# Graph convolutions, a recurrent scan over nodes and gated two-layer graph experts

A Trainium2 kernel in raw Bass, and a series of changes to it. Each change is traced through the code, then its result is given.

The kernel is one block with a program for each engine, ordered against one another by named semaphores that count upward. The vector engine builds one-hot edge tiles for 25 windows of 50 columns, the tensor engine multiplies them into edge counts and weights in PSUM banks 0 to 3, and the scalar engine copies each window out while the first feature product runs in bank 4. Two normalised graph convolutions follow in 12 chunks over four rotating banks: matmul, then a column scale on the vector engine, then a bias and ReLU on the scalar engine. A loop of 1250 recurrent steps, two to a trip, passes gates between tensor, vector, scalar and Pool engines. After that come a graph layer with normalisation and four experts whose operands are split into a high and a low half.

## The inputs

The reference program's inputs, by name, type and shape:

~~~text
x: float32 [1250, 512]
src: int32 [20000]
dst: int32 [20000]
edge_weight: float32 [20000]
L0_gnn_W1: float32 [512, 512]
L0_gnn_b1: float32 [512]
L0_gnn_W2: float32 [512, 512]
L0_gnn_b2: float32 [512]
L0_gnn_W_ih: float32 [1536, 512]
L0_gnn_W_hh: float32 [1536, 512]
L0_gnn_b_ih: float32 [1536]
L0_gnn_b_hh: float32 [1536]
L0_gnn_W_fc: float32 [512, 512]
L0_gnn_b_fc: float32 [512]
L1_gnn_W1: float32 [512, 512]
L1_gnn_b1: float32 [512]
L1_gnn_gamma: float32 [512]
L1_gnn_beta: float32 [512]
L1_gnn_W2: float32 [512, 512]
L1_gnn_b2: float32 [512]
L2_gnn_gate_W: float32 [512, 4]
L2_gnn_gate_b: float32 [4]
L2_gnn_Wl: float32 [4, 2, 512, 512]
L2_gnn_bl: float32 [4, 2, 512]
L2_gnn_Wr: float32 [4, 2, 512, 512]
L3_gnn_W: float32 [512, 512]
~~~

## The kernel

This version passes the check below. Parts that the changes do not touch are left out, as marked.

~~~python
from contextlib import ExitStack
import concourse.bass as bass
from concourse import mybir
ACT = mybir.ActivationFunctionType
ALU = mybir.AluOpType
AX = mybir.AxisListType
F32 = mybir.dt.float32
F16 = mybir.dt.float16
BF16 = mybir.dt.bfloat16
I32 = mybir.dt.int32
N, D, E = 1250, 512, 20000
P = 128
NP, NT = 125, 10
KT = D // P
EP, ET = 125, 160
EH = ET // 2
WD = 50
NW = N // WD
NCH = [(0, 417), (417, 834), (834, 1250)]
NE = 4
LN_EPS = 1e-5
HS = 4096.0
XS = 2.0 ** 10
US = 2.0 ** -15
EXACT = 2048.0
L2_STEPS = 35
WSLOT = KT * D
HOT = 1254
COPIES = 16
H1 = NW // 2
def layout(nc, io):
    ctx = ExitStack()
    with ctx:
        def sb(name, shape, dt=F32):
            return ctx.enter_context(nc.sbuf_tensor(name, shape, dt))
        def sem(name):
            return ctx.enter_context(nc.semaphore(name))
# ... lines 38 to 44 left out
        psum = ctx.enter_context(nc.psum_tensor("psum", [P, 8, 512], F32))
# ... lines 46 to 55 left out
        def weight(ap):
            return ap.rearrange("p (k n) -> p k n", k=KT)
        def wslot(i):
            return weight(ws[:, i * WSLOT:(i + 1) * WSLOT])
# ... lines 60 to 133 left out
        d_cnt = nc.dram_tensor("edge_counts", [NT, NP, N], F32, kind="Internal").ap()
        d_wt = nc.dram_tensor("edge_weights", [NT, NP, N], F32, kind="Internal").ap()
        d_adj = nc.dram_tensor("adj_rows", [NT, NP, N], F32, kind="Internal").ap()
        d_invdeg = nc.dram_tensor("invdeg", [P, N], F32, kind="Internal").ap()
        sems = {}
        def s(name):
            if name not in sems:
                sems[name] = sem(name)
            return sems[name]
        block = ctx.enter_context(nc.Block())
        def w_rows(dst_ap, src):
            return dst_ap, src.rearrange("(k p) n -> p k n", p=P)
        def tiles(ap):
            return ap.rearrange("t p n -> p t n")
        @block.sync
        def _(sp):
            for a, name in enumerate(("src", "dst")):
                sp.dma_start(e_int[0:EH, a], io[name].rearrange("(q h e) -> q h e", h=2, e=EP)).then_inc(s("edges_in"), 16)
            sp.dma_start(e_stage[0:EH, 2], io["edge_weight"].rearrange("(q h e) -> q h e", h=2, e=EP)).then_inc(s("edges_in"), 16)
            sp.dma_start(r1[:], io["xT"].rearrange("(k p) n -> p k n", p=P)).then_inc(s("xcols_in"), 16)
            sp.dma_start(*w_rows(wslot(0), io["W1"])).then_inc(s("w1_in"), 16)
            sp.dma_start(*w_rows(wslot(1), io["W2"])).then_inc(s("w2_in"), 16)
# ... lines 156 to 160 left out
            for q in range(NW // 5):
                sp.wait_ge(s("win_counts"), 5 * q + 5)
                columns = slice(5 * q * WD, (5 * q + 5) * WD)
                sp.dma_start(tiles(d_cnt)[:, :, columns], adj_v[0:NP, :, columns]).then_inc(s(f"cnt_out{5 * q // (NW - 5)}"), 16)
            sp.wait_ge(s("win_weights"), NW)
            sp.dma_start(tiles(d_wt), wt_v[0:NP]).then_inc(s("wt_out"), 16)
            sp.wait_ge(s("invdeg_ready"), 1)
            sp.dma_start(d_invdeg, invdeg_row).then_inc(s("invdeg_out"), 16)
            sp.wait_ge(s("tr_stored"), 3 * NT)
# ... lines 170 to 179 left out
            sp.wait_ge(s("adj_out"), 16)
            sp.dma_start(adj_v[0:NP], tiles(d_adj)).then_inc(s("adj_in"), 16)
            sp.wait_ge(s("pre_done"), 12)
            sp.dma_start(*w_rows(wslot(0), io["W_ihT"][:, 2 * D:3 * D])).then_inc(s("wih_in2"), 16)
# ... lines 184 to 195 left out
            def l2_weights(e, layer):
                for m, name in enumerate((f"Wl{layer}", f"Wr{layer}")):
                    sp.dma_start(wslot(m), io[name][bass.ds(e, 1)].rearrange("e (k p) n -> p (e k) n", p=P)).then_inc(s(f"ew{layer}_in"), 16)
            sp.wait_ge(s("l1h2_done"), NT)
            sp.wait_ge(s("cnt_ready"), NT)
            l2_weights(0, 0)
            with sp.Fori(0, NE) as e:
                sp.wait_ge(s("ew0_split"), e + 1)
                l2_weights(e, 1)
                sp.wait_ge(s("eadd"), e * NT)
                sp.dma_start(l2_bias, io["bl1"][bass.ds(e, 1)].rearrange("e d -> (e d)").partition_broadcast(P)).then_inc(s("eb_in"), 16)
                sp.wait_ge(s("ew1_split"), e + 1)
                l2_weights(sp.snap((e + 1) % NE), 0)
# ... lines 209 to 211 left out
            sp.wait_ge(s("wt_out"), 16)
            sp.dma_start(adj_v[0:NP], tiles(d_wt)).then_inc(s("wt_in"), 16)
            for t in range(NT):
                sp.wait_ge(s("final_ln"), t + 1)
# ... lines 216 to 218 left out
        def _(pool):
            pool.memset(ident[:], 0.0).then_inc(s("ident0"), 1)
            pool.memset(ones[:], 1.0).then_inc(s("const"), 1)
            pool.memset(zero_b, 0.0).then_inc(s("const"), 1)
            pool.memset(minus_half[:], -0.5).then_inc(s("const"), 1)
            pool.memset(big[:, N * 12:], 0.0).then_inc(s("const"), 1)
            pool.memset(src_hot[:, :, N:N + 1], 1.0).then_inc(s("const"), 1)
            pool.memset(src_hot[:, :, N + 1:HOT], 0.0).then_inc(s("const"), 1)
            pool.wait_ge(s("ident0"), 1)
            pool.affine_select(out=ident[:], in_=ident[:], compare_op=ALU.not_equal, fill=1.0, base=0,
                               pattern=[[-1, P]], channel_multiplier=1).then_inc(s("const"), 1)
            small = dict(allow_small_or_imprecise_dtypes=True)
            pool.iota(iota16, [[1, HOT]], base=0, channel_multiplier=0, **small).then_inc(s("const"), 1)
            pool.iota(pair_no[:, 0], [[1, EH]], base=1, channel_multiplier=0, **small).then_inc(s("const"), 1)
            pool.iota(pair_no[:, 1], [[-1, EH]], base=EH, channel_multiplier=0, **small).then_inc(s("const"), 1)
            pool.iota(w_lim, [[WD, 2]], base=0, channel_multiplier=WD, **small).then_inc(s("const"), 1)
            pool.wait_ge(s("deg1_col"), 1)
            pool.tensor_tensor(inv_col[0:NP], inv_col[0:NP], minus_half[0:NP, 0:1].to_broadcast([NP, NT]), ALU.pow).then_inc(s("inv_col_ready"), 1)
            pool.wait_ge(s("top_part"), 1)
            pool.partition_all_reduce(wmax[:, 7:8], wmax[:, 6:7], P, bass.bass_isa.ReduceOp.max).then_inc(s("top_all"), 1)
            for c in range(2):
                pool.sem_inc(s(f"gru_kept{c}"), 2)
            with pool.Fori(0, N // 2) as i:
                for u in range(2):
                    t = 2 * i + u
                    for c in range(2):
# ... lines 245 to 247 left out
                        pool.tensor_tensor(start[:, :, 1:3], new[:, :, 2:3].broadcast_to([P, 2, 2]), signs[:].rearrange("p (j a) -> p j a", a=2), ALU.mult).then_inc(s(f"gru_fresh{c}"), 1)
                        pool.tensor_copy(r1[:, 2 * c:2 * c + 2, bass.ds(t, 1)], upd[:, 1 - u, c, 2:8:4]).then_inc(s(f"gru_kept{c}"), 1)
            def roots(n0, n1):
                for n in range(n0, n1):
                    p = slice(0, P) if NT <= n < NT + KT else slice(0, NP)
                    pool.wait_ge(s("var"), n + 1)
                    pool.tensor_tensor(mv[p, 2:3], mv[p, 2:3], minus_half[p, 0:1], ALU.pow).then_inc(s("root"), 1)
            roots(0, 2 * NT + KT)
            pool.wait_ge(s("top_part"), 2)
            pool.partition_all_reduce(cnt_top[:, 1:2], cnt_top[:, 0:1], P, bass.bass_isa.ReduceOp.max).then_inc(s("top_all"), 1)
            pool.wait_ge(s("top_part"), 3)
            pool.partition_all_reduce(top[:, 4:5], top[:, 5:6], P, bass.bass_isa.ReduceOp.max).then_inc(s("top_all"), 1)
            for n in range(2 * NE + 1):
                pool.wait_ge(s("top_part"), n + 4)
                pool.partition_all_reduce(top[:, 3:4], top[:, 2:3], P, bass.bass_isa.ReduceOp.max).then_inc(s("top_all"), 1)
            roots(2 * NT + KT, 4 * NT + KT)
        @block.tensor
        def _(pe):
            mm = nc.tensor.matmul
            def out_rows(i, bank0, done, stored, base=0):
                if i >= 4:
                    pe.wait_ge(s(stored), base + i - 3)
                return psum[:, bank0 + i % 4]
            def rows_product(name, bank0, cols, w, base=0, before=None):
                for t in range(NT):
                    if before:
                        before(t)
                    o = out_rows(t, bank0, None, f"{name}_stored", base)
                    for k in range(KT):
                        m = mm(o[0:NP], cols[:, k, t * NP:(t + 1) * NP], w[:, k], start=(k == 0), stop=(k == KT - 1))
                    m.then_inc(s(f"{name}_done"), 1)
            def agg_cols(name, bank0, rows, mat, read="stored", first=None):
                i = 0
                for f in range(KT):
                    for n0, n1 in NCH:
                        o = out_rows(i, bank0, None, f"{name}_{read}")
                        for t in range(NT):
                            if first and i == 0:
                                first(t)
                            m = mm(o[:, 0:n1 - n0], rows[0:NP, t, f * P:(f + 1) * P], mat[0:NP, t, n0:n1],
                                   start=(t == 0), stop=(t == NT - 1))
                        m.then_inc(s(f"{name}_done"), 1)
                        i += 1
            def turn(name, t, bank0):
                pe.wait_ge(s(f"{name}_ln"), t + 1)
                if t >= 4:
                    pe.wait_ge(s(f"{name}_turned"), t - 3)
                for k in range(KT):
                    m = nc.tensor.transpose(psum[:, bank0 + t % 4, k * NP:(k + 1) * NP], xr[0:NP, t, k * P:(k + 1) * P], ident[0:NP, 0:NP])
                m.then_inc(s(f"{name}_turn"), 1)
            pe.wait_ge(s("const"), 11)
            pe.wait_ge(s("plan"), 1)
            for a in range(3):
# ... lines 301 to 313 left out
            def h1_half(i, u):
                if u == 0:
                    pe.wait_ge(s("x_staged"), i + 1)
                    pe.wait_ge(s("h1_stored"), i + 1)
                for k in range(2 * u, 2 * u + 2):
                    m = mm(psum[0:NP, 4], x_stage[:, k], wslot(0)[:, k], start=(k == 0), stop=(k == KT - 1), skip_group_check=True)
                if u == 1:
                    m.then_inc(s("h1_done"), 1)
            def window(w, u):
                blocks = pe.value_load(bounds[0:1, 1, bass.ds(w, 1)], min_val=1, max_val=EH)
                before = pe.value_load(bounds[0:1, 2, bass.ds(w, 1)], min_val=0, max_val=EH * (NW + 1))
                pe.wait_ge(s("win_read"), w + 1)
                for b in range(2):
                    mm(psum[:, 2 * u + b, 0:1], zero_b[0:NP, 0:P], zero_b[0:NP, 0:1], start=True, stop=False, skip_group_check=True)
                with pe.Fori(0, blocks) as j:
                    g = before + j
                    for h in range(2):
                        pe.wait_ge(s(f"hot_ready{h}"), g + 1)
                        for t in range(NT):
                            o = psum[:, 2 * u + t // 5, (t % 5) * 2 * WD:(t % 5 + 1) * 2 * WD]
                            for to, columns in ((o, slice(0, 2 * WD)), (o[:, WD:2 * WD], slice(2 * WD, 3 * WD)), (o[:, WD:2 * WD], slice(3 * WD, 4 * WD))):
                                m = mm(to, src_hot[0:EP, h, t * NP:t * NP + P], dst_hot[0:EP, h, columns], start=False, stop=False, skip_group_check=True)
                        m.then_inc(s(f"hot_used{h}"), 1)
                for b in range(2):
                    m = mm(psum[:, 2 * u + b, 0:1], zero_b[0:NP, 0:P], zero_b[0:NP, 0:1], start=False, stop=True, skip_group_check=True)
                m.then_inc(s("win_done"), 1)
            pe.wait_ge(s("w1_in"), 16)
            with pe.Fori(0, H1) as i:
                for u in range(2):
                    h1_half(i, u)
                    window(2 * i + u, u)
            for w in range(2 * H1, NW):
                window(w, w % 2)
            pe.wait_ge(s("win_counts"), NW)
            for t in range(NT):
                m = mm(psum[0:NP, 7, t:t + 1], adj_v[:, NT - 1, t * NP:(t + 1) * NP], ident[:, NP:NP + 1], start=True, stop=True, skip_group_check=True)
            m.then_inc(s("deg"), 1)
            pe.wait_ge(s("win_read"), NW + 2)
            pe.wait_ge(s("h1_stored"), H1 + 1)
            for b, (name, column) in enumerate((("invdeg_col_ready", invdeg_col), ("inv_col_ready", inv_col))):
                pe.wait_ge(s(name), 1)
                for t in range(NT):
                    m = mm(psum[:, 4 * b + t // 4, (t % 4) * NP:(t % 4 + 1) * NP], column[0:NP, t:t + 1].to_broadcast([NP, P]), ident[0:NP, 0:NP],
                           start=True, stop=True, skip_group_check=True)
                m.then_inc(s("inv_rows"), 1)
            pe.wait_ge(s("inv_rows_read"), 1)
            agg_cols("conv1", 4, hn, adj_v, "scaled", first=lambda t: (pe.wait_ge(s("h1_scaled"), t + 1), pe.wait_ge(s("loops"), t + 1)))
            for d in range(NT):
                for q in range(3):
                    n = 3 * d + q
                    if n >= 4:
                        pe.wait_ge(s("tr_stored"), n - 3)
                    for t in range(4 * q, min(4 * q + 4, NT)):
                        m = nc.tensor.transpose(psum[0:NP, n % 4, (t - 4 * q) * NP:(t - 4 * q + 1) * NP], adj_v[0:NP, t, d * NP:(d + 1) * NP], ident[0:NP, 0:NP])
                    m.then_inc(s("tr_done"), 1)
            pe.wait_ge(s("conv1_stored"), 12)
            pe.wait_ge(s("w2_in"), 16)
            rows_product("h2", 4, r2, wslot(1))
            pe.wait_ge(s("h2_stored"), NT)
            pe.wait_ge(s("tr_stored"), 3 * NT)
            agg_cols("conv2", 0, hn, adj_v, "scaled")
            pe.wait_ge(s("conv2_stored"), 12)
            i = 0
            for g in range(3):
                pe.wait_ge(s(f"wih_in{g}"), 16)
                for j in range(KT):
                    for n0, n1 in NCH:
                        o = out_rows(i, 4, None, "pre_stored")
                        for k in range(KT):
                            m = mm(o[:, 0:n1 - n0], wslot(g % 2)[:, k, j * P:(j + 1) * P], r1[:, k, n0:n1], start=(k == 0), stop=(k == KT - 1))
                        m.then_inc(s("pre_done"), 1)
                        i += 1
            pe.wait_ge(s("gru_init"), 1)
            pe.wait_ge(s("whh_split"), 3)
            every = ((0, 0), (0, 1), (1, 0), (1, 1))
            def gru_gate(u, c, kc, g, pieces=every, part=None):
                if part is None:
                    gru_gate(u, c, kc, g, pieces, 1)
                    return gru_gate(u, c, kc, g, pieces, 0)
                for j, k in pieces:
                    at = (4 if g == 2 else 3) * j
                    places = psum[:, 4 * c + g, 0:8 * COPIES].rearrange("p (r a) -> p r a", a=8)[:, :, at:at + 2 - part]
                    state = h16[:, u, kc, 8 * k + 6:8 * k + 8 - part]
                    m = mm(places, whh16[g][:, part, 2 * kc + k, (2 * c + j) * P:(2 * c + j + 1) * P],
                           state.unsqueeze(1).broadcast_to([P, COPIES, 2 - part]), start=(kc == 0 and j == 0 and k == 0 and part == 1),
                           stop=(kc == 1 and k == 1 and part == 0), skip_group_check=True)
                return m
            with pe.Fori(0, N // 2) as i:
                for u in range(2):
                    t = 2 * i + u
                    pe.wait_ge(s("gru_high0"), t + 1)
                    pe.wait_ge(s("gru_put_r0"), t + 1)
                    gru_gate(u, 0, 0, 0, part=1)
                    pe.wait_ge(s("gru_put_nz0"), t + 1)
                    gru_gate(u, 0, 0, 2, part=1)
                    gru_gate(u, 0, 0, 1, part=1)
                    pe.wait_ge(s("gru_low0"), t + 1)
                    for g in range(3):
                        gru_gate(u, 0, 0, g, part=0)
                    pe.wait_ge(s("gru_put_r1"), t + 1)
                    gru_gate(u, 1, 0, 0)
                    pe.wait_ge(s("gru_put_n1"), t + 1)
                    gru_gate(u, 1, 0, 2, every[:2])
                    pe.wait_ge(s("gru_high1"), t + 1)
                    for g in (0, 2):
                        gru_gate(u, 0, 1, g, part=1)
                    pe.wait_ge(s("gru_low1"), t + 1)
# ... lines 421 to 461 left out
            def mm_parts(o, a, b, start, stop):
                for i, (pa, pb) in enumerate(((0, 0), (0, 1), (1, 0))):
                    m = mm(o, a(pa), b(pb), start=start and i == 0, stop=stop and i == 2)
                return m
# ... lines 466 to 468 left out
            def mm_counts(o, counts_left, counts, rows, start):
                def tile(t, c, start, stop):
                    for a in range(2):
                        left, right = (counts(t, c), rows(t, a)) if counts_left else (rows(t, a), counts(t, c))
                        m = mm(o, left, right, start=start and a == 0, stop=stop and a == 1)
                    return m
                for t in range(NT - 1):
                    tile(t, 0, start and t == 0, False)
                with pe.If(lo_runs):
                    for t in range(NT):
                        tile(t, 1, False, False)
                return tile(NT - 1, 0, False, True)
# ... lines 481 to 535 left out
        def _(act):
# ... lines 537 to 549 left out
            def take_rows(name, bank0, base=0, scale=None):
                for t in range(NT):
                    act.wait_ge(s(f"{name}_done"), base + t + 1)
                    if scale is None:
                        m = nc.scalar.copy(hn[0:NP, t], psum[0:NP, bank0 + t % 4])
                    else:
                        m = nc.scalar.activation(hn[0:NP, t], psum[0:NP, bank0 + t % 4], ACT.Copy, scale=scale[0:NP, t:t + 1])
                    m.then_inc(s(f"{name}_stored"), 1)
            def shift_cols(name, dst, bias):
                i = 0
                for f in range(KT):
                    for n0, n1 in NCH:
                        act.wait_ge(s(f"{name}_scaled"), i + 1)
                        nc.scalar.activation(dst[:, f, n0:n1], dst[:, f, n0:n1], ACT.Relu, bias=bias[:, f:f + 1]).then_inc(s(f"{name}_stored"), 1)
                        i += 1
            def take_turned(name, bank0, to=r2):
                for t in range(NT):
                    act.wait_ge(s(f"{name}_turn"), t + 1)
                    nc.scalar.copy(to[:, :, t * NP:(t + 1) * NP], psum[:, bank0 + t % 4, 0:4 * NP].rearrange("p (k n) -> p k n", k=KT)).then_inc(s(f"{name}_turned"), 1)
            act.wait_ge(s("const"), 11)
            nc.scalar.copy(warm[:], ident[:, 0:1]).then_inc(s("warm"), 1)
            act.sem_inc(s("win_read"), 2)
            act.sem_inc(s("h1_stored"), 1)
            def take_window(w, u):
                acc = psum[:, 2 * u:2 * u + 2, 0:10 * WD].rearrange("p b (t c) -> p b t c", c=2 * WD)
                act.wait_ge(s("win_done"), w + 1)
                for place, c0, done in ((adj_v, 0, "win_counts"), (wt_v, WD, "win_weights")):
                    to = place[:, :, bass.ds(w * WD, WD)].rearrange("p (b t) c -> p b t c", b=2)
                    nc.scalar.copy(to, acc[:, :, :, c0:c0 + WD]).then_inc(s(done), 1)
                act.wait_ge(s("win_weights"), w + 1)
                act.sem_inc(s("win_read"), 1)
            def stage(i):
                nc.scalar.copy(x_stage, r1[:, :, bass.ds(i * NT // H1 * NP, NP)]).then_inc(s("x_staged"), 1)
            act.wait_ge(s("xcols_in"), 16)
            stage(0)
            with act.Fori(0, H1) as i:
                take_window(2 * i, 0)
                act.wait_ge(s("h1_done"), i + 1)
                nc.scalar.copy(hn[0:NP, bass.ds(i * NT // H1, 1)].rearrange("p t n -> p (t n)"), psum[0:NP, 4]).then_inc(s("h1_stored"), 1)
                stage((i + 1) % H1)
                take_window(2 * i + 1, 1)
# ... lines 591 to 594 left out
            for t in range(NT):
                nc.scalar.activation(hn[0:NP, t], hn[0:NP, t], ACT.Copy, scale=inv_col[0:NP, t:t + 1]).then_inc(s("h1_scaled"), 1)
            act.wait_ge(s("small_in"), 48)
            shift_cols("conv1", r2, b1c)
# ... lines 599 to 602 left out
            def put(t, c, g):
                columns = psum[:, 4 * c + 2, 3:8:4] if g == 2 else psum[:, 4 * c + g, 2:6:3]
                return nc.scalar.copy(columns, big[:, bass.ds(t * 12 + c * 6 + 2 * g, 2)])
            put(0, 0, 0).then_inc(s("gru_put_r0"), 1)
            put(0, 0, 1)
            put(0, 0, 2).then_inc(s("gru_put_nz0"), 1)
            for g in (0, 2, 1):
                put(0, 1, g).then_inc(s(f"gru_put_{'rzn'[g]}1"), 1)
            with act.Fori(0, N // 2) as i:
                for u in range(2):
                    t = 2 * i + u
                    def gate_r(c):
                        act.wait_ge(s(f"gru_r_sum{c}"), t + 1)
                        nc.scalar.activation(mul_n[:, c, 3:8:4], sum_rz[c][0][:, 2:6:3], ACT.Sigmoid).then_inc(s(f"gru_r{c}"), 1)
                    def gate_z(c):
                        act.wait_ge(s(f"gru_z_sum{c}"), t + 1)
                        nc.scalar.activation(upd_mul[:, c, 2:8:4], sum_rz[c][1][:, 2:6:3], ACT.Sigmoid).then_inc(s(f"gru_z{c}"), 1)
                    def gate_n(c):
                        act.wait_ge(s(f"gru_n_sum{c}"), t + 1)
                        nc.scalar.activation(upd_add[:, c, 0:8:4], sum_n[c][:, 3:8:4], ACT.Tanh).then_inc(s(f"gru_n{c}"), 1)
                    gate_r(0)
                    gate_z(0)
                    put(t + 1, 0, 0).then_inc(s("gru_put_r0"), 1)
                    gate_n(0)
                    gate_r(1)
# ... lines 628 to 636 left out
            for f in range(KT):
                act.wait_ge(s("bn_ready"), f + 1)
                nc.scalar.activation(r1[:, f], r1[:, f], ACT.Relu, scale=bnc[:, 0, f:f + 1], bias=bnc[:, 1, f:f + 1]).then_inc(s("l1norm"), 1)
            take_turned("l1out", 4, r1)
            act.wait_ge(s("l1out_done"), NT)
# ... lines 642 to 645 left out
            for k in range(KT):
                nc.scalar.activation(r2_16[:, 0, k], r1[:, k], ACT.Copy, scale=XS).then_inc(s("x_hi"), 1)
            act.wait_ge(s("gate_in"), 1)
            nc.scalar.activation(gates[0:NP], gates[0:NP], ACT.Exp).then_inc(s("gate_exp"), 1)
# ... lines 650 to 656 left out
            with act.Fori(0, NE // 2) as ei:
                for u in range(2):
                    e = 2 * ei + u
                    b0, b1 = (0, 4) if u == 0 else (4, 0)
                    act.wait_ge(s("ew0_split"), e + 1)
                    nc.scalar.copy(ebias[:], blc[:, bass.ds(e * KT, KT)]).then_inc(s("ebias"), 1)
                    act.wait_ge(s("ebias"), 2 * e + 1)
                    nc.scalar.activation(ebias[:], ebias[:], ACT.Copy, scale=esc[:, 1:2]).then_inc(s("ebias"), 1)
# ... lines 665 to 687 left out
        def _(dve):
            v = nc.vector
            linked, roots = [0], [0]
            def link(ins):
                linked[0] += 1
                ins.then_inc(s("dve_link"), 1)
                dve.wait_ge(s("dve_link"), linked[0])
            def ln_rows(t, name):
                x = xr[0:NP, t]
                link(v.bn_stats(stat[0:NP, 0], x))
                link(v.bn_aggr(mv[0:NP, 0:2], stat[0:NP, 0]))
                roots[0] += 1
                v.tensor_scalar(mv[0:NP, 2:3], mv[0:NP, 1:2], LN_EPS, None, ALU.add).then_inc(s("var"), 1)
                dve.wait_ge(s("root"), roots[0])
                v.tensor_scalar(x, x, mv[0:NP, 0:1], mv[0:NP, 2:3], ALU.subtract, ALU.mult).then_inc(s(name), 1)
            dve.wait_ge(s("edges_in"), 48)
            link(v.tensor_copy(e_stage[0:EH, 0:2], e_int[0:EH]))
            dve.sem_inc(s("plan"), 1)
            pair_dst = e_stage[0:EH, 1].rearrange("p h e -> p (h e)")
            link(v.tensor_reduce(p_lim[:, 0:1], pair_dst, AX.X, ALU.min))
            link(v.tensor_reduce(p_lim[:, 1:2], pair_dst, AX.X, ALU.max))
            dve.sem_inc(s("plan"), 1)
            dve.wait_ge(s("plan_turned"), 1)
            link(v.tensor_copy(e_col[0:EP], psum[0:EP, 0:3, 0:ET]))
            link(v.memset(w_part[0:EP, :, 0], 1.0))
            rest = e_w
            for a in range(3):
                link(v.tensor_copy(w_bf[0:EP], rest[0:EP]))
                link(v.tensor_copy(w_part[0:EP, :, a + 1], w_bf[0:EP]))
                if a < 2:
                    link(v.tensor_tensor(w_res[0:EP, a], rest[0:EP], w_bf[0:EP], ALU.subtract))
                    rest = w_res[:, a]
            dve.wait_ge(s("const"), 11)
            dve.wait_ge(s("plan_turned"), 2)
            link(v.tensor_scalar(hit[0:NW], psum[0:NW, 3, 0:EH], w_lim[0:NW, 1:2], None, ALU.is_lt))
            link(v.scalar_tensor_tensor(out=hit_b[0:NW], in0=psum[0:NW, 3, EH:2 * EH], scalar=w_lim[0:NW, 0:1], in1=hit[0:NW], op0=ALU.is_ge, op1=ALU.mult))
            for a in range(2):
                link(v.tensor_tensor(hit[0:NW], hit_b[0:NW], pair_no[0:NW, a], ALU.mult))
                link(v.tensor_reduce(span[0:NW, a:a + 1], hit[0:NW], AX.X, ALU.max))
            dve.sem_inc(s("plan"), 1)
            dve.wait_ge(s("plan_turned"), 3)
            last, first, count, total, before = (row[:, a] for a in range(5))
            link(v.tensor_scalar(first, psum[0:1, 4, NW:2 * NW], -1.0, float(EH), ALU.mult, ALU.add))
            link(v.tensor_scalar(first, first, float(EH - 1), None, ALU.min))
            link(v.tensor_copy(last, psum[0:1, 4, 0:NW]))
            link(v.scalar_tensor_tensor(out=last, in0=first, scalar=1.0, in1=last, op0=ALU.add, op1=ALU.max))
            link(v.tensor_tensor(count, last, first, ALU.subtract))
            link(v.tensor_tensor_scan(total, ones[0:1, 0:NW], count, 0.0, ALU.mult, ALU.add))
            link(v.tensor_tensor(before, total, count, ALU.subtract))
            offset = row[:, 5]
            link(v.tensor_scalar(before, before, float(EH), None, ALU.add))
            link(v.tensor_tensor(offset, before, first, ALU.subtract))
            link(v.scalar_tensor_tensor(out=offset, in0=offset, scalar=float(EH), in1=last, op0=ALU.mult, op1=ALU.add))
            link(v.tensor_scalar(offset, offset, -1.0, None, ALU.add))
            for a, val in enumerate((first, count, before, offset)):
                link(v.tensor_copy(bounds[:, a], val))
            dve.sem_inc(s("plan"), 1)
            for h in range(2):
                dve.sem_inc(s(f"hot_used{h}"), EH + 1)
                dve.sem_inc(s(f"hot_ready{h}"), EH)
            with dve.Fori(0, NW) as w:
                first = dve.value_load(bounds[0:1, 0, bass.ds(w, 1)], min_val=0, max_val=EH - 1)
                packed = dve.value_load(bounds[0:1, 3, bass.ds(w, 1)], min_val=0, max_val=EH * EH * (NW + 2))
                end, offset = dve.snap(packed % EH + 1), dve.snap(packed // EH)
                with dve.Fori(first, end) as pair:
                    for h in range(2):
                        column = pair + h * EH
                        dve.wait_ge(s(f"hot_used{h}"), offset + pair + 1)
                        v.tensor_scalar(src_hot[0:EP, h, 0:N], iota16[0:EP, 0:N], e_src[0:EP, bass.ds(column, 1)], None, ALU.is_equal)
                        v.scalar_tensor_tensor(
                            out=dst_hot[0:EP, h].rearrange("p (a c) -> p a c", a=4),
                            in0=iota16[0:EP, bass.ds(w * WD, WD)].unsqueeze(1).broadcast_to([EP, 4, WD]), scalar=e_dst[0:EP, bass.ds(column, 1)],
                            in1=w_part[0:EP, bass.ds(column, 1), :].rearrange("p t a -> p (t a)").unsqueeze(2).broadcast_to([EP, 4, WD]),
                            op0=ALU.is_equal, op1=ALU.mult).then_inc(s(f"hot_ready{h}"), 1)
            dve.wait_ge(s("deg"), 1)
            v.tensor_scalar(inv_col[0:NP], psum[0:NP, 7, 0:NT], 1.0, None, ALU.add).then_inc(s("deg1_col"), 1)
            link(v.tensor_scalar(invdeg_col[0:NP], psum[0:NP, 7, 0:NT], 1.0, None, ALU.max))
            link(v.reciprocal(invdeg_col[0:NP], invdeg_col[0:NP]))
            dve.sem_inc(s("invdeg_col_ready"), 1)
            for t in range(NT):
                if t in (0, NT - 2):
                    dve.wait_ge(s(f"cnt_out{t // (NT - 2)}"), (64, 16)[t // (NT - 2)])
                diag = adj_v[0:NP, t, t * NP:(t + 1) * NP]
                v.tensor_tensor(diag, diag, ident[0:NP, 0:NP], ALU.add).then_inc(s("loops"), 1)
            for b, row_of in enumerate((invdeg_row, inv_row)):
                dve.wait_ge(s("inv_rows"), b + 1)
                for c in range(3):
                    n0, n1 = 4 * NP * c, min(4 * NP * (c + 1), N)
                    link(v.tensor_copy(row_of[:, n0:n1], psum[:, 4 * b + c, 0:n1 - n0]))
                dve.sem_inc(s(("invdeg_ready", "inv_rows_read")[b]), 1)
            dve.wait_ge(s("x_in"), 16)
            dve.wait_ge(s("bfc_in"), 16)
            link(v.tensor_tensor(xr[0:NP], xr[0:NP], fc_bias[0:NP].unsqueeze(1).broadcast_to([NP, NT, D]), ALU.add))
            def scale_cols(name, bank0, dst, i0, i1):
                for i in range(i0, i1):
                    n0, n1 = NCH[i % 3]
                    dve.wait_ge(s(f"{name}_done"), i + 1)
                    v.tensor_tensor(dst[:, i // 3, n0:n1], psum[:, bank0 + i % 4, 0:n1 - n0], inv_row[:, n0:n1], ALU.mult).then_inc(s(f"{name}_scaled"), 1)
            scale_cols("conv1", 4, r2, 0, 12)
            dve.wait_ge(s("wt_out"), 16)
            for d in range(NT):
                for q in range(3):
                    n = 3 * d + q
                    dve.wait_ge(s("tr_done"), n + 1)
                    width = min(4, NT - 4 * q) * NP
                    v.scalar_tensor_tensor(out=wt_v[0:NP, d, 4 * q * NP:4 * q * NP + width], in0=psum[0:NP, n % 4, 0:width], scalar=inv_col[0:NP, d:d + 1],
                                           in1=inv_row[0:NP, 4 * q * NP:4 * q * NP + width], op0=ALU.mult, op1=ALU.mult).then_inc(s("tr_stored"), 1)
            scale_cols("conv2", 0, r1, 0, 4)
            dve.wait_ge(s("whh_in"), 48)
            for g, place in enumerate((whh[0], whh[1], ws[:, WSLOT:2 * WSLOT])):
                link(v.tensor_reduce(wmax[:, 2 * g:2 * g + 1], place, AX.X, ALU.max))
                link(v.tensor_reduce(wmax[:, 2 * g + 1:2 * g + 2], place, AX.X, ALU.min))
            link(v.tensor_scalar(wmax[:, 8:11], wmax[:, 1:6:2], -1.0, None, ALU.mult))
            link(v.tensor_tensor(wmax[:, 8:11], wmax[:, 8:11], wmax[:, 0:6:2], ALU.max))
            link(v.tensor_reduce(wmax[:, 6:7], wmax[:, 8:11], AX.X, ALU.max))
            dve.sem_inc(s("top_part"), 1)
            scale_cols("conv2", 0, r1, 4, 6)
            dve.wait_ge(s("top_all"), 1)
            link(v.tensor_scalar(wmax[:, 7:8], wmax[:, 7:8], 2.0 ** -60, None, ALU.max))
            bits = wmax[:, 7:8].bitcast(I32)
            link(v.tensor_scalar(bits, bits, 0x7F800000, None, ALU.bitwise_and))
            one = float(1 << 23)
            scl_i, scw_i = scl[:].bitcast(I32), scw[:].bitcast(I32)
            link(v.tensor_scalar(scw_i[:, 0:1], bits, -1.0, (13 + 2 * 127) * one, ALU.mult, ALU.add))
            link(v.tensor_scalar(scl_i[:, 0:1], scw_i[:, 0:1], 12 * one, None, ALU.add))
            link(v.tensor_scalar(scl_i[:, 1:2], scl_i[:, 0:1], -1.0, 2 * 127 * one, ALU.mult, ALU.add))
            link(v.tensor_scalar(scw[:, 1:2], scw[:, 0:1], -1.0, None, ALU.mult))
            def split(g, source):
                flat = whh[g].bitcast(F16)
                hi, lo = flat[:, 0:WSLOT], flat[:, WSLOT:2 * WSLOT]
                sc = scw[:, 1:2] if g == 1 else scw[:, 0:1]
                link(v.tensor_scalar(hi, source, sc, None, ALU.mult))
                link(v.scalar_tensor_tensor(out=lo, in0=source, scalar=sc, in1=hi, op0=ALU.mult, op1=ALU.subtract))
                dve.sem_inc(s("whh_split"), 1)
            for g in range(2):
                link(v.tensor_copy(ws[:, 0:WSLOT], whh[g]))
                split(g, ws[:, 0:WSLOT])
                scale_cols("conv2", 0, r1, 6 + 2 * g, 8 + 2 * g)
            scale_cols("conv2", 0, r1, 10, 12)
            split(2, ws[:, WSLOT:2 * WSLOT])
            link(v.tensor_tensor(pbias[:, 0:8], bihc[:, 0:8], bhhc[:, 0:8], ALU.add))
            link(v.tensor_copy(pbias[:, 8:12], bihc[:, 8:12]))
            link(v.tensor_scalar(pbias[:, 4:8], pbias[:, 4:8], -1.0, None, ALU.mult))
            dve.wait_ge(s("adj_out"), 16)
            dve.wait_ge(s("invdeg_out"), 16)
            i = 0
            for g in range(3):
                for j in range(KT):
                    for n0, n1 in NCH:
                        dve.wait_ge(s("pre_done"), i + 1)
                        q = (j // 2) * 6 + g * 2 + j % 2
                        v.tensor_scalar(pi_v[:, n0:n1, q], psum[:, 4 + i % 4, 0:n1 - n0], -1.0 if g == 1 else 1.0,
                                        pbias[:, 4 * g + j:4 * g + j + 1], ALU.mult, ALU.add).then_inc(s("pre_stored"), 1)
                        i += 1
# ... lines 842 to 844 left out
            link(v.memset(mul_rz[:, 0:6:3], 0.0))
            link(v.tensor_copy(mul_rz[:, 2:6:3], scl[:, 1:2].to_broadcast([P, 2])))
            link(v.memset(mul_n[:], 1.0))
            link(v.memset(mul_n[:, :, 0:8:4], 0.0))
# ... lines 849 to 864 left out
            def scan_rz(t, c, g):
                dve.wait_ge(s(f"gru_{'rz'[g]}_mm{c}"), t + 1)
                v.tensor_tensor_scan(sum_rz[c][g], mul_rz[:], psum[:, 4 * c + g, 0:6], 0.0, ALU.mult, ALU.add).then_inc(s(f"gru_{'rz'[g]}_sum{c}"), 1)
            def scan_n(t, c):
                dve.wait_ge(s(f"gru_r{c}"), t + 1)
                dve.wait_ge(s(f"gru_n_mm{c}"), t + 1)
                v.tensor_tensor_scan(sum_n[c], mul_n[:, c], psum[:, 4 * c + 2, 0:8], 0.0, ALU.mult, ALU.add).then_inc(s(f"gru_n_sum{c}"), 1)
            def arrived(t, c):
                for gate in "nz" if c == 0 else "zn":
                    dve.wait_ge(s(f"gru_{gate}{c}"), t + 1)
                dve.wait_ge(s(f"gru_fresh{c}"), t + 1)
            def high_part(u, c):
                v.tensor_tensor_scan(h16[:, 1 - u, c, 0:16:2], upd_mul[:, c], upd_add[:, c], 0.0, ALU.mult, ALU.add).then_inc(s(f"gru_high{c}"), 1)
            def update(t, u, c):
                dve.wait_ge(s(f"gru_kept{c}"), t + 1)
                v.tensor_tensor_scan(upd[:, 1 - u, c], upd_mul[:, c], upd_add[:, c], 0.0, ALU.mult, ALU.add).then_inc(s(f"gru_upd{c}"), 1)
            def low_part(t, made, u, c):
                if c == 0:
                    dve.wait_ge(s("gru_upd0"), t + 1)
                    dve.wait_ge(s("gru_high0"), made)
                else:
                    dve.wait_ge(s("gru_high1"), made)
                    dve.wait_ge(s("gru_upd1"), t + 1)
                v.tensor_tensor(h16[:, 1 - u, c, 7:16:8], upd[:, 1 - u, c, 3:8:4], h16[:, 1 - u, c, 6:16:8], ALU.subtract).then_inc(s(f"gru_low{c}"), 1)
# ... lines 889 to 912 left out
            for t in range(NT):
                dve.wait_ge(s("l1h1_done"), t + 1)
                v.tensor_tensor(hn[0:NP, t], psum[0:NP, 4 + t % 4], l1_bias[0:NP], ALU.add).then_inc(s("l1h1_stored"), 1)
            dve.wait_ge(s("cnt_in"), 16)
            dve.wait_ge(s("invdeg_in"), 16)
# ... lines 918 to 938 left out
            for t in range(NT):
                dve.wait_ge(s("l1h2_done"), t + 1)
                v.tensor_tensor(hn[0:NP, t], psum[0:NP, 4 + t % 4], l1_bias[0:NP], ALU.add).then_inc(s("l1h2_stored"), 1)
            for t in range(NT):
                dve.wait_ge(s("l1out_done"), t + 1)
# ... lines 944 to 954 left out
            def step(ins):
                if expert[0] is None:
                    link(ins)
                else:
                    steps[0] += 1
                    ins.then_inc(s("l2_link"), 1)
                    dve.wait_ge(s("l2_link"), expert[0] * L2_STEPS + steps[0])
            def power(to, of, shift):
                step(v.tensor_scalar(to.bitcast(I32), of.bitcast(I32), 0x7F800000, None, ALU.bitwise_and))
                step(v.tensor_scalar(to.bitcast(I32), to.bitcast(I32), -1.0, (shift + 2 * 127) * one, ALU.mult, ALU.add))
# ... lines 965 to 987 left out
            def split_weight(layer, m):
                to = l2w16[2 * layer + m]
                scale = esc[:, 2 * layer:2 * layer + 1]
                step(v.tensor_scalar(to[:, 0], wslot(m), scale, None, ALU.mult))
                last = v.scalar_tensor_tensor(out=to[:, 1], in0=wslot(m), scalar=scale, in1=to[:, 0], op0=ALU.mult, op1=ALU.subtract)
                if m == 1:
                    last.then_inc(s(f"ew{layer}_split"), 1)
# ... lines 995 to 1019 left out
            for k in range(KT):
                dve.wait_ge(s("x_hi"), NT + k + 1)
                v.scalar_tensor_tensor(out=r2_16[:, 1, k], in0=r1[:, k], scalar=XS, in1=r2_16[:, 0, k], op0=ALU.mult, op1=ALU.subtract).then_inc(s("x_split"), 1)
            scales(0, 4)
            def lower(i):
                f, (n0, n1) = i // 3, NCH[i % 3]
                dve.wait_ge(s("part_hi"), i + 1)
                link(v.tensor_tensor(agg_x[f][:, 1, n0:n1], layer1_f32[i % 2][:, 0:n1 - n0], agg_x[f][:, 0, n0:n1], ALU.subtract))
# ... lines 1028 to 1037 left out
            with dve.Fori(0, NE // 2) as ei:
                for u in range(2):
# ... lines 1040 to 1059 left out
                    for t in range(NT):
# ... lines 1061 to 1065 left out
                        step(v.tensor_tensor(tmp, tmp, l2_bias[0:NP], ALU.add))
                        v.tensor_scalar(tmp, tmp, 0.0, gsel[0:NP, bass.ds(e, 1), t:t + 1].rearrange("p a t -> p (a t)"), ALU.max, ALU.mult).then_inc(s("eweighted"), 1)
                        dve.wait_ge(s("eweighted"), e * NT + t + 1)
                        v.tensor_tensor(xr[0:NP, t], xr[0:NP, t], tmp, ALU.add).then_inc(s("eadd"), 1)
# ... lines 1070 to 1085 left out
def kernel(**inputs):
# ... lines 1087 to 1090 left out
    def cols(x):
        return x.reshape(-1, P).T
# ... lines 1093 to 1105 left out
    io = {k[3:]: nc.dram_tensor(k, x.shape, mybir.dt.from_np(x.dtype), kind="ExternalInput").ap() for k, x in arrays.items()}
    io["out"] = nc.dram_tensor("out", (N, D), F32, kind="ExternalOutput").ap()
# ... lines 1108 to 1111 left out
~~~

## The check

Each version is built for the chip and then run in the instruction-level simulator with its race detector on. The run must end, and the outputs must be finite and agree with the reference within bounds. A version can fail by a data race (a PSUM bank conflict among them), a semaphore race, a deadlock, NaN or inf, wrong values, a read of memory that it has not written, or a refusal by the build. The simulator fills memory that was never written with NaN and refuses most reads of bytes that still belong to an earlier tile.

## Change 1, to the kernel above

~~~diff
--- before.py
+++ after.py
@@ -371,7 +371,7 @@
             rows_product("h2", 4, r2, wslot(1))
             pe.wait_ge(s("h2_stored"), NT)
             pe.wait_ge(s("tr_stored"), 3 * NT)
-            agg_cols("conv2", 0, hn, adj_v, "scaled")
+            agg_cols("conv2", 0, hn, adj_v)
             pe.wait_ge(s("conv2_stored"), 12)
             i = 0
             for g in range(3):
@@ -385,6 +385,7 @@
                         i += 1
             pe.wait_ge(s("gru_init"), 1)
             pe.wait_ge(s("whh_split"), 3)
+            pe.wait_ge(s("gru_put_r0"), 1)
             every = ((0, 0), (0, 1), (1, 0), (1, 1))
             def gru_gate(u, c, kc, g, pieces=every, part=None):
                 if part is None:
~~~

The change makes `agg_cols("conv2", ...)` gate its reuse of PSUM banks on `conv2_stored` instead of `conv2_scaled`, and adds one wait on `gru_put_r0` before the recurrent loop. Two things are to be checked: whether each `conv2_stored` count follows the `scale_cols` read of the bank and is reached without further tensor-engine work, and whether `gru_put_r0` reaches 1 before anything depends on that loop.

`agg_cols` makes 12 chunks, four `f` by three `NCH`, on banks 0 to 3. From chunk 4 on, `out_rows` waits for count `i - 3` of its semaphore. `scale_cols` reads chunk i's bank and adds to `conv2_scaled`. `shift_cols` runs `act.wait_ge(s(f"{name}_scaled"), i + 1)` before the activation that adds to `{name}_stored`. Count `i - 3` of `conv2_stored` thus follows the read of chunk i - 4, the previous user of the bank. That activation works in place on `dst`, outside PSUM, and its only wait is on the scale. Chunks 0 to 3 wait for nothing in `out_rows`, so counts 1 to 4 rest on products already issued, and every later count rests on a chunk four back. The vector engine's other waits between its scales, `whh_in` and `top_all`, stood before the same counts when `conv2_scaled` was the gate.

`put(0, 0, 0).then_inc(s("gru_put_r0"), 1)` stands before the scalar engine's recurrent loop. The tensor engine's first step already requires `gru_put_r0` at `t + 1`, which is 1 for t = 0. Between the added wait and that one it issues no matmul and no increment, only the wait on `gru_high0`. The same condition is met slightly earlier, and nothing that feeds it is held back.

Verdict: it passes the check.

Result: the version passed the check.

## Change 2, to the kernel above

~~~diff
--- before.py
+++ after.py
@@ -353,11 +353,12 @@
             for b, (name, column) in enumerate((("invdeg_col_ready", invdeg_col), ("inv_col_ready", inv_col))):
                 pe.wait_ge(s(name), 1)
                 for t in range(NT):
-                    m = mm(psum[:, 4 * b + t // 4, (t % 4) * NP:(t % 4 + 1) * NP], column[0:NP, t:t + 1].to_broadcast([NP, P]), ident[0:NP, 0:NP],
+                    m = mm(psum[:, 4 - 4 * b + t // 4, (t % 4) * NP:(t % 4 + 1) * NP], column[0:NP, t:t + 1].to_broadcast([NP, P]), ident[0:NP, 0:NP],
                            start=True, stop=True, skip_group_check=True)
                 m.then_inc(s("inv_rows"), 1)
+            pe.wait_ge(s("invdeg_ready"), 1)
+            agg_cols("conv1", 4, hn, adj_v, "scaled", first=lambda t: (pe.wait_ge(s("h1_scaled"), t + 1), pe.wait_ge(s("loops"), t + 1)))
             pe.wait_ge(s("inv_rows_read"), 1)
-            agg_cols("conv1", 4, hn, adj_v, "scaled", first=lambda t: (pe.wait_ge(s("h1_scaled"), t + 1), pe.wait_ge(s("loops"), t + 1)))
             for d in range(NT):
                 for q in range(3):
                     n = 3 * d + q
@@ -385,6 +386,7 @@
                         i += 1
             pe.wait_ge(s("gru_init"), 1)
             pe.wait_ge(s("whh_split"), 3)
+            pe.wait_ge(s("gru_put_r0"), 1)
             every = ((0, 0), (0, 1), (1, 0), (1, 1))
             def gru_gate(u, c, kc, g, pieces=every, part=None):
                 if part is None:
@@ -402,7 +404,6 @@
                 for u in range(2):
                     t = 2 * i + u
                     pe.wait_ge(s("gru_high0"), t + 1)
-                    pe.wait_ge(s("gru_put_r0"), t + 1)
                     gru_gate(u, 0, 0, 0, part=1)
                     pe.wait_ge(s("gru_put_nz0"), t + 1)
                     gru_gate(u, 0, 0, 2, part=1)
@@ -764,17 +765,20 @@
             link(v.tensor_scalar(invdeg_col[0:NP], psum[0:NP, 7, 0:NT], 1.0, None, ALU.max))
             link(v.reciprocal(invdeg_col[0:NP], invdeg_col[0:NP]))
             dve.sem_inc(s("invdeg_col_ready"), 1)
-            for t in range(NT):
-                if t in (0, NT - 2):
-                    dve.wait_ge(s(f"cnt_out{t // (NT - 2)}"), (64, 16)[t // (NT - 2)])
-                diag = adj_v[0:NP, t, t * NP:(t + 1) * NP]
-                v.tensor_tensor(diag, diag, ident[0:NP, 0:NP], ALU.add).then_inc(s("loops"), 1)
+            def add_loops(t0, t1):
+                for t in range(t0, t1):
+                    diag = adj_v[0:NP, t, t * NP:(t + 1) * NP]
+                    v.tensor_tensor(diag, diag, ident[0:NP, 0:NP], ALU.add).then_inc(s("loops"), 1)
+            dve.wait_ge(s("cnt_out0"), 64)
+            add_loops(0, NT - 2)
             for b, row_of in enumerate((invdeg_row, inv_row)):
                 dve.wait_ge(s("inv_rows"), b + 1)
                 for c in range(3):
                     n0, n1 = 4 * NP * c, min(4 * NP * (c + 1), N)
-                    link(v.tensor_copy(row_of[:, n0:n1], psum[:, 4 * b + c, 0:n1 - n0]))
+                    link(v.tensor_copy(row_of[:, n0:n1], psum[:, 4 - 4 * b + c, 0:n1 - n0]))
                 dve.sem_inc(s(("invdeg_ready", "inv_rows_read")[b]), 1)
+            dve.wait_ge(s("cnt_out1"), 16)
+            add_loops(NT - 2, NT)
             dve.wait_ge(s("x_in"), 16)
             dve.wait_ge(s("bfc_in"), 16)
             link(v.tensor_tensor(xr[0:NP], xr[0:NP], fc_bias[0:NP].unsqueeze(1).broadcast_to([NP, NT, D]), ALU.add))
@@ -801,7 +805,6 @@
             link(v.tensor_tensor(wmax[:, 8:11], wmax[:, 8:11], wmax[:, 0:6:2], ALU.max))
             link(v.tensor_reduce(wmax[:, 6:7], wmax[:, 8:11], AX.X, ALU.max))
             dve.sem_inc(s("top_part"), 1)
-            scale_cols("conv2", 0, r1, 4, 6)
             dve.wait_ge(s("top_all"), 1)
             link(v.tensor_scalar(wmax[:, 7:8], wmax[:, 7:8], 2.0 ** -60, None, ALU.max))
             bits = wmax[:, 7:8].bitcast(I32)
@@ -819,11 +822,11 @@
                 link(v.tensor_scalar(hi, source, sc, None, ALU.mult))
                 link(v.scalar_tensor_tensor(out=lo, in0=source, scalar=sc, in1=hi, op0=ALU.mult, op1=ALU.subtract))
                 dve.sem_inc(s("whh_split"), 1)
+            dve.wait_ge(s("h1_done"), NT)
             for g in range(2):
                 link(v.tensor_copy(ws[:, 0:WSLOT], whh[g]))
                 split(g, ws[:, 0:WSLOT])
-                scale_cols("conv2", 0, r1, 6 + 2 * g, 8 + 2 * g)
-            scale_cols("conv2", 0, r1, 10, 12)
+            dve.wait_ge(s("conv2_done"), 12)
             split(2, ws[:, WSLOT:2 * WSLOT])
             link(v.tensor_tensor(pbias[:, 0:8], bihc[:, 0:8], bhhc[:, 0:8], ALU.add))
             link(v.tensor_copy(pbias[:, 8:12], bihc[:, 8:12]))
~~~

The change swaps the inverse-degree rows' PSUM banks, reorders conv1 and `loops`, hoists the `gru_put_r0` wait, and replaces later conv2 `scale_cols` calls with waits on `h1_done` and `conv2_done`. Two things are to be checked: whether `conv2_scaled` reaches every count that `agg_cols` and `shift_cols` await, and whether all reads of `wslot(0)` precede the copies into `ws[:, 0:WSLOT]`.

`agg_cols` makes 12 conv2 chunks on four banks. From chunk 4 on, `out_rows` waits for `conv2_scaled` at `i - 3`, so chunk 7 needs 4 and chunk 8 needs 5. On the vector engine `scale_cols("conv2", 0, r1, 0, 4)` remains, with four increments; the calls for 4 to 6, 6 to 10 and 10 to 12 are removed. The tensor engine finishes chunk 7, leaves `conv2_done` at 8 and parks on 5. `shift_cols` parks on 5 too. The vector engine's `dve.wait_ge(s("conv2_done"), 12)` needs chunks 8 to 11, which are the ones held.

`h1_half` reads `wslot(0)`, and `H1` is 12, so `h1_done` reaches 12 and the wait for 10 passes. That count leaves two trips uncovered. The vector engine has already waited for `deg`, though, whose matmuls stand behind every `h1_half`, and the Trainium skill's TensorE page says that matmuls complete in program order. The `W1` reads are therefore over before the copies.

The slot is safe, but tensor and scalar engines wait for a fifth scale while the vector engine waits for the tensor engine's chunks: a deadlock.

Verdict: it deadlocks.

Result: the version deadlocked.

~~~text
DeadlockException: Deadlock detected!
simulate(): machine quiescent with 54 timeline(s) still parked — deadlock:
  core 0 I-1152: parked on DeviceAcquire { device: Engine { engine: PE, component: WAIT_STAGE }, role: OTHER, parts: DeviceParts { mask: 65535, mode: 0 } }
  core 0 I-1152: parked on SemWait { wait: SyncWait { sync_type: semaphore, id: 188, ant_name: Some("conv2_scaled"), wait_mode: sem_ge_imm, wait_value: Some(5), wait_reg: None }, receive_overhead_ns: 29 }
  core 0 I-1153: parked on DeviceAcquire { device: Engine { engine: PE, component: WAIT_STAGE }, role: OTHER, parts: DeviceParts { mask: 65535, mode: 0 } }
  core 0 I-1154: parked on DeviceAcquire { device: Engine { engine: PE, component: WAIT_STAGE }, role: OTHER, parts: DeviceParts { mask: 65535, mode: 0 } }
[cut]
~~~

## Change 3, to the kernel above

~~~diff
--- before.py
+++ after.py
@@ -353,11 +353,12 @@
             for b, (name, column) in enumerate((("invdeg_col_ready", invdeg_col), ("inv_col_ready", inv_col))):
                 pe.wait_ge(s(name), 1)
                 for t in range(NT):
-                    m = mm(psum[:, 4 * b + t // 4, (t % 4) * NP:(t % 4 + 1) * NP], column[0:NP, t:t + 1].to_broadcast([NP, P]), ident[0:NP, 0:NP],
+                    m = mm(psum[:, 4 - 4 * b + t // 4, (t % 4) * NP:(t % 4 + 1) * NP], column[0:NP, t:t + 1].to_broadcast([NP, P]), ident[0:NP, 0:NP],
                            start=True, stop=True, skip_group_check=True)
                 m.then_inc(s("inv_rows"), 1)
+            pe.wait_ge(s("invdeg_ready"), 1)
+            agg_cols("conv1", 4, hn, adj_v, "scaled", first=lambda t: (pe.wait_ge(s("h1_scaled"), t + 1), pe.wait_ge(s("loops"), t + 1)))
             pe.wait_ge(s("inv_rows_read"), 1)
-            agg_cols("conv1", 4, hn, adj_v, "scaled", first=lambda t: (pe.wait_ge(s("h1_scaled"), t + 1), pe.wait_ge(s("loops"), t + 1)))
             for d in range(NT):
                 for q in range(3):
                     n = 3 * d + q
@@ -385,6 +386,7 @@
                         i += 1
             pe.wait_ge(s("gru_init"), 1)
             pe.wait_ge(s("whh_split"), 3)
+            pe.wait_ge(s("gru_put_r0"), 1)
             every = ((0, 0), (0, 1), (1, 0), (1, 1))
             def gru_gate(u, c, kc, g, pieces=every, part=None):
                 if part is None:
@@ -402,7 +404,6 @@
                 for u in range(2):
                     t = 2 * i + u
                     pe.wait_ge(s("gru_high0"), t + 1)
-                    pe.wait_ge(s("gru_put_r0"), t + 1)
                     gru_gate(u, 0, 0, 0, part=1)
                     pe.wait_ge(s("gru_put_nz0"), t + 1)
                     gru_gate(u, 0, 0, 2, part=1)
@@ -764,17 +765,20 @@
             link(v.tensor_scalar(invdeg_col[0:NP], psum[0:NP, 7, 0:NT], 1.0, None, ALU.max))
             link(v.reciprocal(invdeg_col[0:NP], invdeg_col[0:NP]))
             dve.sem_inc(s("invdeg_col_ready"), 1)
-            for t in range(NT):
-                if t in (0, NT - 2):
-                    dve.wait_ge(s(f"cnt_out{t // (NT - 2)}"), (64, 16)[t // (NT - 2)])
-                diag = adj_v[0:NP, t, t * NP:(t + 1) * NP]
-                v.tensor_tensor(diag, diag, ident[0:NP, 0:NP], ALU.add).then_inc(s("loops"), 1)
+            def add_loops(t0, t1):
+                for t in range(t0, t1):
+                    diag = adj_v[0:NP, t, t * NP:(t + 1) * NP]
+                    v.tensor_tensor(diag, diag, ident[0:NP, 0:NP], ALU.add).then_inc(s("loops"), 1)
+            dve.wait_ge(s("cnt_out0"), 64)
+            add_loops(0, NT - 2)
             for b, row_of in enumerate((invdeg_row, inv_row)):
                 dve.wait_ge(s("inv_rows"), b + 1)
                 for c in range(3):
                     n0, n1 = 4 * NP * c, min(4 * NP * (c + 1), N)
-                    link(v.tensor_copy(row_of[:, n0:n1], psum[:, 4 * b + c, 0:n1 - n0]))
+                    link(v.tensor_copy(row_of[:, n0:n1], psum[:, 4 - 4 * b + c, 0:n1 - n0]))
                 dve.sem_inc(s(("invdeg_ready", "inv_rows_read")[b]), 1)
+            dve.wait_ge(s("cnt_out1"), 16)
+            add_loops(NT - 2, NT)
             dve.wait_ge(s("x_in"), 16)
             dve.wait_ge(s("bfc_in"), 16)
             link(v.tensor_tensor(xr[0:NP], xr[0:NP], fc_bias[0:NP].unsqueeze(1).broadcast_to([NP, NT, D]), ALU.add))
~~~

The change swaps the PSUM banks of the two inverse-degree rows, starts conv1 after `invdeg_ready`, delays the last two `loops` additions, and hoists the `gru_put_r0` wait out of the recurrent loop. Two things are to be checked: whether banks 4 to 7 have been read before conv1 writes them, and whether each `put(t + 1, 0, 0)` is ordered before the next step's `gru_gate` matmuls.

With `4 - 4 * b + t // 4`, `invdeg_col` fills banks 4 to 6 and `inv_col` banks 0 to 2. Earlier users are done: `h1_stored` at 13 frees bank 4, `win_read` at 27 frees banks 0 to 3. The vector engine copies banks 4 to 6 under `link` and then raises `invdeg_ready`. Its two reads of bank 7 precede `inv_col_ready` and `invdeg_col_ready`, both awaited. So conv1 finds banks 4 to 7 read, and the transposes into banks 0 to 3 stay behind `inv_rows_read`. The last `loops` need `inv_rows` at 2, raised before conv1, and `cnt_out1`, which rests on finished windows.

`put(t + 1, 0, 0)` writes columns 2 and 5 of bank 0, a bank in which `gru_gate` writes other columns. It precedes `gate_n(0)` on the scalar engine, whose queue the Trainium skill's PSUM page calls strict FIFO. `gate_n(0)` raises `gru_n0`, `arrived` waits for it, and `high_part` reads `upd_add` and raises `gru_high0`. The next step opens on that count, one above this step's. The hoisted wait covers `put(0, 0, 0)`.

Verdict: it passes the check.

Result: the version passed the check.
